# A change to a kernel

A Trainium2 kernel in raw Bass for eight cores. Each change is traced through the code before it is run; then its result is given, and at the end why.

## The inputs

From the reference program:

~~~python
kernel_name = 'mk_seq_postln_d1_jaxref_2048_4cf0e2'
def setup_inputs(seed: int = 0):
    np.random.seed(seed)
    _w = jnp.asarray
    def _L0_attn_setup():
        import jax, jax.numpy as jnp
        import numpy as np
        DIM = 2048
        H = 16
        KV = 4
        D = DIM // H
        G = H // KV
        ROPE_MAX = 2048
        def _rope_cache():
            inv_freq = 1.0 / 10000.0 ** (jnp.arange(0, D, 2, dtype=jnp.float32) / D)
            t = jnp.arange(ROPE_MAX, dtype=jnp.float32)
            freqs = jnp.einsum('i,j->ij', t, inv_freq)
            emb = jnp.concatenate([freqs, freqs], axis=-1)
            return (jnp.cos(emb)[None, None], jnp.sin(emb)[None, None])
        def _rotate_half(x):
            x1, x2 = jnp.split(x, 2, axis=-1)
            return jnp.concatenate([-x2, x1], axis=-1)
        key = jax.random.key(seed)
        ks = jax.random.split(key, 9)
        s = 0.02
        return {'x': jax.random.normal(ks[0], (2, 2048, DIM), dtype=jnp.float32), 'wq': jax.random.normal(ks[1], (DIM, DIM), dtype=jnp.float32) * s, 'bq': jax.random.normal(ks[2], (DIM,), dtype=jnp.float32) * s, 'wk': jax.random.normal(ks[3], (D * KV, DIM), dtype=jnp.float32) * s, 'bk': jax.random.normal(ks[4], (D * KV,), dtype=jnp.float32) * s, 'wv': jax.random.normal(ks[5], (D * KV, DIM), dtype=jnp.float32) * s, 'bv': jax.random.normal(ks[6], (D * KV,), dtype=jnp.float32) * s, 'wo': jax.random.normal(ks[7], (DIM, DIM), dtype=jnp.float32) * s, 'bo': jax.random.normal(ks[8], (DIM,), dtype=jnp.float32) * s}
    _L0_attn_in = _L0_attn_setup()
    def _L0_ffn_setup():
        import jax, jax.numpy as jnp
        import numpy as np
        QMAX = 127.0
        EPS = 1e-08
        def _quant_dequant(v, axis):
            scale = jnp.max(jnp.abs(v), axis=axis, keepdims=True) / QMAX
            scale = jnp.maximum(scale, EPS)
            q = jnp.clip(jnp.round(v / scale), -QMAX, QMAX)
            return q * scale
        def _ste(v, axis):
            return v + jax.lax.stop_gradient(_quant_dequant(v, axis) - v)
        key = jax.random.key(seed)
        k1, k2, k3 = jax.random.split(key, 3)
        H, I = (2048, 5632)
        x = jax.random.normal(k1, (4, 2048, H), dtype=jnp.float32)
        w_gate_up = jax.random.normal(k2, (2 * I, H), dtype=jnp.float32) * H ** (-0.5)
        w_down = jax.random.normal(k3, (H, I), dtype=jnp.float32) * I ** (-0.5)
        return {'x': x, 'w_gate_up': w_gate_up, 'w_down': w_down}
    _L0_ffn_in = _L0_ffn_setup()
    _d = {
        "L0_attn_x": _L0_attn_in["x"],
        "L0_attn_wq": _L0_attn_in["wq"],
        "L0_attn_bq": _L0_attn_in["bq"],
        "L0_attn_wk": _L0_attn_in["wk"],
        "L0_attn_bk": _L0_attn_in["bk"],
        "L0_attn_wv": _L0_attn_in["wv"],
        "L0_attn_bv": _L0_attn_in["bv"],
        "L0_attn_wo": _L0_attn_in["wo"],
        "L0_attn_bo": _L0_attn_in["bo"],
        "L0_ffn_w_gate_up": _L0_ffn_in["w_gate_up"],
        "L0_ffn_w_down": _L0_ffn_in["w_down"],
    }
    _x0 = _d["L0_attn_x"]
    _d["L0_attn_x"] = jax.random.normal(jax.random.fold_in(jax.random.key(seed), 1), (4, 4096, 2048), dtype=_x0.dtype)
    del _x0
    return _d
~~~

## The kernel

This version passes the check below. Parts that the changes do not touch are left out, as marked.

~~~python
import contextlib
import numpy as np
import ml_dtypes
import concourse.bass as bass
import concourse.mybir as mybir
from concourse.bass_utils import run_bass_kernel_spmd
F32 = mybir.dt.float32
BF16 = mybir.dt.bfloat16
F16 = mybir.dt.float16
I32 = mybir.dt.int32
AF = mybir.ActivationFunctionType
ALU = mybir.AluOpType
AX = mybir.AxisListType
# ... lines 14 to 16 left out
        self.S, self.C, self.I, self.H, self.KV, self.TG = (4096, 2048, 5632,
                                                            16, 4, 1024)
        self.T = self.S // 2
        self.D = 128
        self.NC = self.C // 128
# ... lines 22 to 24 left out
        self.NI = self.I // 128
        self.NT = self.T // 128
        self.G = self.H // self.KV
        self.NOB = self.C // 512
def host_consts(cfg):
    D, H, G, TG = cfg.D, cfg.H, cfg.G, cfg.TG
    half = D // 2
# ... lines 32 to 49 left out
def host_beta(cfg, core_half):
    NG, NS, T = cfg.NG, cfg.NS, cfg.T
# ... lines 52 to 70 left out
class Prog:
# ... lines 72 to 74 left out
    def op(self, eng, meth, *args, waits=(), inc=None, **kw):
# ... lines 76 to 78 left out
        self.ops[eng].append((meth, args, kw, tuple(waits), inc))
        return tot
    def wait(self, eng, sem, val):
        if val > 0:
            self.ops[eng].append(("__wait__", (sem, val), {}, (), None))
    def sem_inc(self, eng, sem, k=1):
        tot = sem.will(k)
        self.ops[eng].append(("__inc__", (sem, k), {}, (), None))
# ... lines 87 to 118 left out
def _build(cfg, collect=None, fix=None):
    nc = bass.Bass("TRN2", target_bir_lowering=False)
    S, T, C, I, H, KV, HD, TG = (cfg.S, cfg.T, cfg.C, cfg.I, cfg.H, cfg.KV,
                                cfg.D, cfg.TG)
    NC, NS, NG, NMIX, NI, NT, NOB, G4 = (cfg.NC, cfg.NS, cfg.NG, cfg.NMIX,
# ... lines 124 to 147 left out
    x2_d = dt("x2_d", [T, C], BF16, kind="Internal").ap()
    h_d = dt("h_d", [T // 512, 128, NI * 512], F32, kind="Internal").ap()
    w2T_d = dt("w2T_d", [NC, 128, I], BF16, kind="Internal").ap()
    P = Prog()
    es = contextlib.ExitStack()
    with es:
        _s = lambda nm: Sem(es, nc, nm)
        pe, ve, ac, gp, bar = (_s("pe"), _s("ve"), _s("ac"), _s("gp"),
                               _s("bar"))
        def V(meth, *a, w=(), **k):
            return (ve, P.op("vector", meth, *a, waits=w, inc=(ve, 1), **k))
        def A(out, in_, func, w=(), **k):
            k.setdefault("bias", 0.0)
            k.setdefault("scale", 1.0)
            return (ac, P.op("scalar", "activation", out, in_, func, waits=w,
                             inc=(ac, 1), **k))
        def M(meth, *a, w=(), last=False, **k):
            n = P.op("tensor", meth, *a, waits=w,
                     inc=(pe, 1) if last else None, **k)
            return (pe, n) if last else None
        def GO(meth, *a, w=(), **k):
            return (gp, P.op("gpsimd", meth, *a, waits=w, inc=(gp, 1), **k))
        def D(sem, out, in_, w=()):
            return (sem, P.op("sync", "dma_start", out=out, in_=in_, waits=w,
                              inc=(sem, 16)))
        def GD(sem, out, in_, w=()):
            return (sem, P.op("gpsimd", "dma_start", out=out, in_=in_,
                              waits=w, inc=(sem, 16)))
        def barrier():
            for eng in Prog.ENGS:
                P.sem_inc(eng, bar, 1)
            t = bar.n
            for eng in Prog.ENGS:
                P.wait(eng, bar, t)
        def bcast3(ap, n):
            return bass.AP(ap.tensor, ap.offset,
                           [[ap.ap[0][0], 128], [0, n], [1, ap.ap[-1][1]]])
        BASE = 16512
        R2 = 65536
        CO = 131072
        R3 = CO + 4960
        def at(name, off, cols, dtp):
            return nc.alloc_sbuf_tensor_at(name, [128, cols], dtp,
                                           offset=BASE + off)
        co = [CO]
        def const(name, cols, dtp, size):
            t = at(name, co[0], cols, dtp)
            co[0] += (cols * size + 31) // 32 * 32
            assert co[0] <= R3
            return t
        onesb = const("onesb", 128, BF16, 2)
        onesf32 = const("onesf32", 128, F32, 4)
        idf32 = const("idf32", 128, F32, 4)
        idf16 = const("idf16", 128, F16, 2)
        beta = const("beta_s", NG * NS, F32, 4)
        bqs = const("bqs", H, F32, 4)
        bk = const("bk_s", KV, F32, 4)
        kmx = const("kmx", KV * 8, F32, 4)
        k2m = const("k2m", KV, F32, 4)
        q2c = const("q2c", 4, F32, 4)
        betaM = [const(f"betaM{i}", NS, F32, 4) for i in range(2)]
        sx_all = const("sx_all", NT, F32, 4)
        s1a = const("s1a", 2 * NI, F32, 4)
        s2a = const("s2a", NC, F32, 4)
        sha = const("sha", NT, F32, 4)
        rra = const("rra", NT, F32, 4)
# ... lines 214 to 220 stand in the diff
              for i in range(2)]
        pV = nc.alloc_psum_tensor("pV", [128, 1024], F32)
        pM = nc.alloc_psum_tensor("pM", [128, 1024], F32)
        half = lambda t, i: t[:, i * 512:(i + 1) * 512]
        xo = at("xo", 0, 32768, BF16)
        k_fm = at("k_fm", R2, KV * S, BF16)
        v_tm = at("v_tm", R2 + 32768, NS * KVD, BF16)
        stg = [at(f"stg{i}", R3 + i * 8192, 2048, F32) for i in range(3)]
        wkb = at("wkb_s", R3 + 24576, 8192, BF16)
        wvb = at("wvb_s", R3 + 40960, 8192, BF16)
        bvb = at("bvb", R3 + 57344, KVD, F32)
        tree_s = [at(f"tree{i}", R3 + i * 4096, 2048, BF16) for i in range(4)]
        pvraw = at("pvraw", R3 + 16384, TG, F32)
        rcp = at("rcp", R3 + 20480, TG, F32)
        ato = [at(f"ato{i}", R3 + 24576 + i * 2048, TG, BF16)
               for i in range(2)]
        pring = at("pring", R3 + 28672, 12 * TG, BF16)
        wqb = [at("wq0", R3 + 59392, 2048, BF16),
               at("wq1", R3 + 53248, 2048, BF16)]
        qpre = at("qpre", R3 + 63488, TG, BF16)
        qh = [at("qh0", R3 + 65536, TG, BF16), at("qh1", R3 + 57344, TG, BF16)]
        sq = at("sq", R3 + 67584, TG, BF16)
        mask = at("mask_s", R3 + 69632, TG, BF16)
        rts = at("rts_s", R3 + 71680, H * HD, BF16)
        wo = at("wo_s", 0, NC * C, BF16)
        xqT = at("xqT", R2, NC * T, BF16)
        xt = [at(f"xt{i}", R3 + 28672 + i * 8192, C, F32) for i in range(2)]
        bob = at("bob", R3 + 45056, C, F32)
        ati = [at("ati0", R3 + 59392, 2048, BF16),
               at("ati1", R3 + 53248, 2048, BF16)]
        q16 = [at("q160", R3 + 63488, C, F16), at("q161", R3 + 67584, C, F16)]
        x2b = at("x2b", R3 + 71680, C, BF16)
        wraw = ([at("wraw0", R3, C, F32)] +
                [at(f"wraw{i}", (i - 1) * 8192, C, F32) for i in (1, 2, 3)])
        wq16 = [at("wqh0", R3 + 8192, C, F16), at("wqh1", R3 + 28672, C, F16)]
        wT = [[at("wT00", R3 + 12288, C, BF16), at("wT01", R3 + 16384, C, BF16)],
              [at("wT10", R3 + 32768, C, BF16), at("wT11", R3 + 36864, C, BF16)]]
        rowb = at("rowb", R3 + 20480, T, F32)
        hmax = at("hmax", R3 + 40960, T, F32)
        w2Ts = at("w2Ts", R3 + 49152, I, BF16)
        sg = [at(f"sgl{i}", R3 + 60416 + i * 2048, 512, F32) for i in range(2)]
        hab = [at(f"hab{i}", R3 + 64512 + i * 2048, 512, F32)
               for i in range(2)]
        hst = [at(f"hst{i}", R3 + 68608 + i * 2048, 512, F32)
               for i in range(4)]
        w2raw = at("w2raw", 24576, I, F32)
        w2q16 = at("w2q16", 47104, I, F16)
        gt = [at(f"gt{i}", 58368 + i * 2048, 512, F32) for i in range(2)]
        ldc = _s("ldc")
        t_ob = V("memset", onesb[:], 1.0)
        t_o = V("memset", onesf32[:], 1.0)
        t_c = V("memset", c1536[:], 1536.0)
        t_eps = V("memset", ceps[:], 1e-5)
        D(ldc, bk[:], bk_d)
        D(ldc, bqs[:], bq_d)
        D(ldc, beta[:], beta_d)
        n_c = D(ldc, bvb[:], bass.AP(bv_d.tensor, bv_d.offset,
                                     [[0, 128], [1, KVD]]))
        lst = [_s(f"lst{i}") for i in range(3)]
        lwq = [_s("lwq0"), _s("lwq1")]
        sc_n = 0
        st_free = {}
        def stage(src, cast_eng, dst, w=()):
            nonlocal sc_n
            i = sc_n % 3
            sc_n += 1
            ld = D(lst[i], stg[i][:], src,
# ... lines 288 to 313 left out
        n_id = D(ldr, idf16[:], idh_d)
# ... lines 315 to 323 left out
        banks = [half(pS[0], 0), half(pS[0], 1), half(pS[1], 0),
# ... lines 325 to 404 left out
        def q_pre(n):
            h = n % H
            qs[n] = A(qpre[:], pM[:], AF.Identity, bias=bqs[:, h:h + 1],
                      scale=128.0 ** -0.5, w=[q_mm[n], t_bq])
            m_free[0] = m_free[1] = [qs[n]]
        def q_rot(n):
            h = n % H
            tok = None
            for th in range(2):
                tok = M("matmul", half(pM, th), rts[:, h * 128:(h + 1) * 128],
                        qpre[:, th * 512:(th + 1) * 512], start=True,
                        stop=True, w=[qs[n], n_id] + m_free[th],
                        last=(th == 1))
# ... lines 418 to 445 left out
        for o in range(8):
# ... lines 447 to 452 left out
            if o == 0:
                bs = [(bn + i) % 6 for i in range(4)]
                tk = {}
# ... lines 456 to 496 left out
        t = V("tensor_reduce", k2m[:], kmx[:].rearrange("p (k o) -> p k o",
                                                        k=KV),
              axis=AX.X, op=ALU.max, w=[kmx_t])
# ... lines 500 to 514 left out
        def scores(k):
# ... lines 516 to 525 left out
            for th in range(2):
                s_tok[k] = M("matmul", half(pS[k % 2], th),
# ... lines 528 to 530 left out
                             last=(th == 1))
        def exps(k):
# ... lines 533 to 540 left out
            e_tok[k] = A(slot(k), pS[k % 2][:], AF.Exp,
                         bias=betaM[n % 2][:, kb:kb + 1], w=w)
# ... lines 543 to 632 left out
        def load_at(tt, w):
            g = tt // 8
            src = at_d[g].rearrange("h p t -> p h t")[
                :, :, (tt % 8) * 128:(tt % 8 + 1) * 128]
            at_ld[tt] = D(lat[tt % 2],
                          ati[tt % 2][:].rearrange("p (h t) -> p h t", t=128),
                          src, w=list(w) + [at_st[g * H + H - 2],
# ... lines 640 to 711 left out
        def transposes(srcs, first):
# ... lines 713 to 717 left out
            for j, s in enumerate(srcs):
                tok = M("transpose", ps[:, j * 128:(j + 1) * 128], s,
                        idf16[:], w=w if j == 0 else (),
                        last=(j == len(srcs) - 1))
            return b, ps, tok
        wld, quant_t, sc_t, rc_t = {}, {}, {}, {}
        wtr_t, wt_ev, mm_done = {}, {}, {}
# ... lines 725 to 748 left out
        def quant(r, w=()):
            if r >= 2 * NI:
                return
            b = qbuf(r)
            wl = list(w) + ([wtr_t[q_user[b]]] if b in q_user else [])
            quant_t[r] = A(wq16[b][:], wraw[rbuf(r)][:], AF.Identity,
                           bias=c1536[:], scale=qsc[:, 4 + r % 4:5 + r % 4],
                           w=[rc_t[r], t_c, wld[r]] + wl)
            q_user[b] = r
            if r >= 2:
                load_w(r + 4)
        def w_transposes(p, k, w=()):
            if not 0 <= p < NI:
                return
            r, hf = 2 * p + k // 2, k % 2
            b, ps, tok = transposes(
                [wq16[qbuf(r)][:, (hf * 8 + j) * 128:(hf * 8 + j + 1) * 128]
                 for j in range(8)], [quant_t[r], n_id])
            wtr_t[r] = tok
            t = V("tensor_scalar",
                  wT[p % 2][r % 2][:, hf * 1024:(hf + 1) * 1024], ps, 1536.0,
                  None, ALU.subtract,
                  w=[tok] + list(w) + ([mm_done[p - 2]] if p >= 2 else []))
            trb["ev"][b] = t
            wt_ev[p, k] = t
        xev = {}
        def x_transposes(tt):
            for hf in range(2):
                b, ps, tok = transposes(
                    [q16[tt % 2][:, (hf * 8 + j) * 128:(hf * 8 + j + 1) * 128]
                     for j in range(8)], [qx_t[tt], n_id])
                q16_rd[tt] = tok
                o = xqT[:, hf * 8 * T + tt * 128:]
                dst = bass.AP(o.tensor, o.offset,
                              [[o.ap[0][0], 128], [T, 8], [1, 128]])
                t = V("tensor_scalar", dst,
                      ps.rearrange("p (k c) -> p k c", k=8), 1536.0, None,
                      ALU.subtract, w=[tok])
                trb["ev"][b] = t
                xev[tt] = t
        def row_of(cols, dst, tmp, wcol, ps, wps):
            tr = None
            for j in range(4):
                t1 = V("tensor_scalar", tmp[:, j * 128:(j + 1) * 128],
                       onesf32[:], cols[j], None, ALU.mult,
                       w=[t_o] + (list(wcol) if j == 0 else []))
            for j in range(4):
                tr = M("transpose", ps[:, j * 128:(j + 1) * 128],
                       tmp[:, j * 128:(j + 1) * 128], idf32[:],
                       w=[t1, n_id] + list(wps) if j == 0 else (),
                       last=(j == 3))
            return tr, V("tensor_copy", dst, ps[:, 0:512], w=[tr])
        t_row, sx_t = {}, {}
        tr_prev = []
        def x_row(k, tmp, ps, w):
            nonlocal tr_prev
            tr, t_row[k] = row_of(
                [sx_all[:, k * 4 + j:k * 4 + j + 1] for j in range(4)],
                rowb[:, k * 512:(k + 1) * 512], tmp,
                [sx_t[k * 4 + 3]] + list(w) + tr_prev, ps,
                [pv_cp[NH - 1]] + tr_prev)
            tr_prev = [tr, t_row[k]]
        y_ev = {}
        rows_tmp = at("rows_tmp", R3 + 12288, 512, F32)
        load_xt(0)
        load_xt(1)
        for tt in range(NT):
            for ob in range(NOB):
                bank = banks[ob]
                tok = None
                w = [at_ld[tt], wo_ld]
                w += [y_ev[tt - 1, ob]] if tt else [e_tok[NK - 1],
                                                   e_tok[NK - 2]]
                for h in range(H):
                    tok = M("matmul", bank, ati[tt % 2][:, h * 128:(h + 1) * 128],
                            wo[:, h * C + ob * 512:h * C + (ob + 1) * 512],
                            start=(h == 0), stop=(h == H - 1),
                            w=w if h == 0 else (), last=(h == H - 1))
                y = xt[tt % 2]
                y_ev[tt, ob] = V("tensor_tensor",
                                 y[:, ob * 512:(ob + 1) * 512], bank,
                                 y[:, ob * 512:(ob + 1) * 512], ALU.add,
                                 w=[tok, xb_t[tt]])
                t = V("bn_stats", bst[:, ob * 6:(ob + 1) * 6],
                      y[:, ob * 512:(ob + 1) * 512], w=[y_ev[tt, ob]])
                if ob == 2:
                    if tt:
                        x_transposes(tt - 1)
                        if tt % 4 == 0:
                            x_row(tt // 4 - 1, rows_tmp, half(pV, 0),
                                  [norm_t[NH - 1]])
                    if tt == 14:
                        w_transposes(0, 0)
                        w_transposes(0, 1)
                    if tt == 15:
                        w_transposes(0, 2)
                        w_transposes(0, 3)
            wo_mm = tok
            t = V("bn_aggr", lnst[:, 0:2],
                  bst[:].rearrange("p (a b) -> p a b", b=6), w=[t])
            t = A(lnst[:, 2:3], lnst[:, 1:2], AF.Sqrt, bias=ceps[:],
                  w=[t, t_eps])
            t = V("reciprocal", lnst[:, 3:4], lnst[:, 2:3], w=[t])
            tn = V("tensor_scalar", y[:], y[:], lnst[:, 0:1], lnst[:, 3:4],
                   ALU.subtract, ALU.mult, w=[t])
            t = V("reduce_max", lnw[:, 0:1], y[:], axis=AX.X,
                  apply_absolute_value=True, w=[tn])
            sx_t[tt] = V("tensor_scalar", sx_all[:, tt:tt + 1], lnw[:, 0:1],
                         1.0 / 127.0, 1e-8, ALU.mult, ALU.max, w=[t])
            t = V("reciprocal", lnw[:, 1 + tt % 2:2 + tt % 2],
                  sx_all[:, tt:tt + 1],
                  w=[sx_t[tt]] + ([qx_t[tt - 2]] if tt >= 2 else []))
            qx_t[tt] = A(q16[tt % 2][:], y[:], AF.Identity, bias=c1536[:],
                         scale=lnw[:, 1 + tt % 2:2 + tt % 2],
                         w=[t, tn, t_c] +
                         ([q16_rd[tt - 2]] if tt >= 2 else []))
            x2c_t[tt] = A(x2b[:], y[:], AF.Identity,
                          w=[tn] + ([x2_st[tt - 1]] if tt else []))
            xt_free[tt] = [x2c_t[tt], qx_t[tt]]
            x2_st[tt] = D(sx2, x2_d[tt * 128:(tt + 1) * 128, :], x2b[:],
                          w=[x2c_t[tt]])
            if tt + 2 < NT:
                load_at(tt + 2, [wo_mm])
            load_xt(tt + 2)
            if tt == 0:
                sums(NH - 1)
                for part in range(4):
                    recip(NH - 1, part)
# ... lines 877 to 879 left out
            if tt == 13:
                absmax(0)
                quant(0)
                load_w(1)
            if tt == 14:
                absmax(1)
                quant(1)
        lw2 = _s("lw2")
        sp_w2 = _s("sp_w2")
        sp_h4 = [_s(f"sp_h{i}") for i in range(4)]
        w2ld, w2quant_t = {}, {}
        def load_w2(b):
            if b < NC:
                w2ld[b] = D(lw2, w2raw[:], w2_d[b * 128:(b + 1) * 128, :],
                            w=[w2quant_t[b - 1]] if b else [wo_mm])
# ... lines 895 to 899 left out
        xr = [xt_free[NT - 2][0], xt_free[NT - 1][0], x2_st[NT - 1]]
        t_hz = V("memset", hmax[:], 0.0, w=xr + [(gp, gp.n)])
        w2rc, w2tr, w2store = {}, {}, {}
        def w2_absmax(b, part):
            q = qsc[:, 8 + part:9 + part]
            HI = I // 2
            t = V("reduce_max", q, w2raw[:, part * HI:(part + 1) * HI],
                  axis=AX.X, apply_absolute_value=True, w=[w2ld[b]])
            if part:
                t = V("tensor_tensor", qsc[:, 10:11], qsc[:, 8:9],
                      qsc[:, 9:10], ALU.max, w=[t])
                t = V("tensor_scalar", s2a[:, b:b + 1], qsc[:, 10:11],
                      1.0 / 127.0, 1e-8, ALU.mult, ALU.max, w=[t])
                w2rc[b] = V("reciprocal", qsc[:, 11:12], s2a[:, b:b + 1],
                            w=[t] + ([w2quant_t[b - 1]] if b else []))
        def w2_quant(b):
            w2quant_t[b] = A(w2q16[:], w2raw[:], AF.Identity, bias=c1536[:],
                             scale=qsc[:, 11:12],
                             w=[w2rc[b], w2ld[b]] +
                             ([w2tr[b - 1]] if b else []))
            load_w2(b + 1)
        def w2_batch(b, j):
            n = min(8, NI - j * 8)
            bk, ps, tok = transposes(
                [w2q16[:, (j * 8 + i) * 128:(j * 8 + i + 1) * 128]
                 for i in range(n)], [w2quant_t[b]])
            w2tr[b] = tok
            w = [tok]
            if j == 0:
                w += [w2store[b - 1]] if b else [wo_mm, q16_rd[NT - 1]]
            t = V("tensor_scalar", w2Ts[:, j * 1024:j * 1024 + n * 128],
                  ps[:, 0:n * 128], 1536.0, None, ALU.subtract, w=w)
            trb["ev"][bk] = t
            if j == (NI - 1) // 8:
                w2store[b] = D(sp_w2, w2T_d[b], w2Ts[:], w=[t])
# ... lines 935 to 951 stand in the diff
                         ALU.mult,
                         w=[silu_t[s], sc_t[2 * p + 1]] +
                         ([hs_t[s - 4], hmo[s - 4]] if s >= 4 else
                          xr + tr_prev + [q16_rd[NT - 1]]))
            hs_t[s] = D(sp_h4[s % 4], h_d[k][:, p * 512:(p + 1) * 512],
                        hst[s % 4][:], w=[stt_t[s]])
            ab_t = A(hab[s % 2][:], hst[s % 4][:], AF.Abs,
                     w=[stt_t[s]] + ([hmo[s - 2]] if s >= 2 else []))
            hm_t[k] = V("tensor_tensor", hmax[:, k * 512:(k + 1) * 512],
# ... lines 961 to 968 stand in the diff
            elif s == 1:
                absmax(3)
                quant(3, xr)
            elif s == 2:
                w_transposes(1, 0, xr)
                w_transposes(1, 1)
                quant(4)
# ... lines 976 to 987 stand in the diff
                absmax(2 * (p + 2))
            if k == 3:
                absmax(2 * (p + 2) + 1)
            if s >= 1:
                finish_h(s - 1)
            wm = [wt_ev[p, 1], wt_ev[p, 3], t_row.get(k, t_hz)]
            if s >= 3:
                wm.append(stt_t[s - 3])
            else:
                wm += [y_ev[NT - 1, 3], t_row[2 if s == 0 else 3]]
            if p == 0:
                wm.append(xev[k * 4 + 3])
            tok = None
            for gu in range(2):
                for c in range(NC):
                    tok = M("matmul", pGU[s % 3][:, gu * 512:(gu + 1) * 512],
                            wT[p % 2][gu][:, c * 128:(c + 1) * 128],
                            xqT[:, c * T + k * 512:c * T + (k + 1) * 512],
                            start=(c == 0), stop=(c == NC - 1),
                            w=wm if gu == 0 and c == 0 else (),
                            last=(c == NC - 1))
            if k == 3:
                mm_done[p] = tok
            if s == 0:
                x_transposes(NT - 1)
                x_row(3, hst[0], half(pV, 0), xr + [q16_rd[NT - 1]])
            gt_t[s] = V("tensor_tensor", gt[s % 2][:], pGU[s % 3][:, 0:512],
                        rowb[:, k * 512:(k + 1) * 512], ALU.mult,
                        w=[tok] + ([silu_t[s - 2]] if s >= 2 else []))
            silu_t[s] = A(sg[s % 2][:], gt[s % 2][:], AF.Silu,
# ... lines 1018 to 1198 stand in the diff
            P.wait("sync", so_[i], so_[i].n)
        blk = es.enter_context(nc.Block())
        @blk.sync
        def _(e):
            P.replay("sync", e, nc, collect, fix)
        @blk.tensor
        def _(e):
            P.replay("tensor", e, nc, collect, fix)
        @blk.vector
        def _(e):
            P.replay("vector", e, nc, collect, fix)
        @blk.scalar
        def _(e):
            P.replay("scalar", e, nc, collect, fix)
        @blk.gpsimd
        def _(e):
            P.replay("gpsimd", e, nc, collect, fix)
    return nc
def build(cfg):
    m = {}
    _build(cfg, collect=m)
    return _build(cfg, fix=m)
def make_in_maps(cfg, x, wq, bq_, wk, bk_, wv, bv_, wo, bo_, w1, w2,
                 n_cores=8):
    consts = host_consts(cfg)
# ... lines 1224 to 1229 left out
    shared = dict(
        wqb=cc(f(wq).T.reshape(16, 128, cfg.H, cfg.D).transpose(2, 1, 0, 3)
# ... lines 1232 to 1234 left out
        bqT=cc(f(bq_).reshape(cfg.H, cfg.D).T),
        bkT=cc(f(bk_).reshape(cfg.KV, cfg.D).T),
# ... lines 1237 to 1239 left out
    for c in range(n_cores):
        b, hf = divmod(c, 2)
        r = hf * cfg.T
        xrot = np.roll(x[b], -r, axis=0)
        xb = xrot.reshape(8, 512, 4, 4, 128).transpose(0, 2, 4, 3, 1)
        in_maps.append(dict(shared, xb=cc(xb.reshape(8, 4, 128, 2048)),
                            x_own=cc(x[b, r:r + cfg.T]),
                            beta=host_beta(cfg, hf)))
    return in_maps
def kernel(L0_attn_x, L0_attn_wq, L0_attn_bq, L0_attn_wk, L0_attn_bk,
# ... lines 1250 to 1257 left out
    res = run_bass_kernel_spmd(nc, in_maps, core_ids=list(range(8)))
    B = x.shape[0]
    outs = np.empty((B, cfg.S, cfg.C), dtype=np.float32)
    for c in range(8):
        b, half = divmod(c, 2)
        outs[b, half * cfg.T:(half + 1) * cfg.T] = res.results[c]["out"]
    return outs
~~~

## The check

Each version is built for the chip and then run in the instruction-level simulator with its race detector on. The run must end, and the outputs must be finite and agree with the reference within bounds. A version can fail by a data race, a semaphore race, a deadlock, NaN or inf, wrong values, a read of memory that it has not written, or a refusal by the build. The simulator fills memory that was never written with NaN and refuses most reads of bytes that still belong to an earlier tile.

## Change 1, to the kernel above

~~~diff
--- before.py
+++ after.py
@@ -214,7 +214,7 @@
         qsc = const("qsc", 16, F32, 4)
         c1536 = const("c1536", 1, F32, 4)
         ceps = const("ceps", 1, F32, 4)
-        bst = const("bst", 24, F32, 4)
+        bst = const("bst", 96, F32, 4)
         lnst = const("lnst", 8, F32, 4)
         lnw = const("lnw", 8, F32, 4)
         pS = [nc.alloc_psum_tensor(f"pS{i}", [128, 1024], F32)
@@ -935,17 +935,17 @@
         NST = 4 * NI
         w2plan = {}
         for b in range(NC):
-            s0 = (NST - 14) * b // NC
+            s0 = (NST - 24) * b // NC
             for i, f in enumerate(
                     [lambda b=b: w2_absmax(b, 0), lambda b=b: w2_absmax(b, 1),
                      lambda b=b: w2_quant(b)] +
                     [lambda b=b, j=j: w2_batch(b, j)
                      for j in range((NI + 7) // 8)]):
-                w2plan.setdefault(s0 + 4 + i, []).append(f)
+                w2plan.setdefault(s0 + 4 + i + (i > 2), []).append(f)
         silu_t, gt_t, stt_t, hm_t, hs_t, hmo = {}, {}, {}, {}, {}, {}
         pGU = [pS[0], pS[1], pV]
         def finish_h(s):
-            p, k = divmod(s, 4)
+            p, k = steps[s]
             stt_t[s] = V("scalar_tensor_tensor", hst[s % 4][:],
                          pGU[s % 3][:, 512:1024],
                          s1a[:, 2 * p + 1:2 * p + 2], sg[s % 2][:], ALU.mult,
@@ -961,8 +961,138 @@
                         hab[s % 2][:], hmax[:, k * 512:(k + 1) * 512],
                         ALU.max, w=[ab_t, hm_t.get(k, t_hz)])
             hmo[s] = hm_t[k]
+        HI2 = NI // 2
+        HW = HI2 * 128
+        MAGIC = 12582912.0
+        lsl = [_s(f"lsl{i}") for i in range(3)]
+        lhr = [_s("lhr0"), _s("lhr1")]
+        lx2 = [_s(f"lx2{i}") for i in range(6)]
+        so_ = [_s(f"so{i}") for i in range(4)]
+        slab = [at("slab0", 0, HI2 * 512, BF16),
+                at("slab1", R2, HI2 * 512, BF16),
+                at("slab2", R2 + 22528, HI2 * 512, BF16)]
+        hraw = [at("hraw0", 24576, HW, F32), at("hraw1", 35840, HW, F32)]
+        hq = [[at(f"hq{i}{j}", o, HW, BF16) for j, o in enumerate(oo)]
+              for i, oo in enumerate(((47104, R3), (52736, R3 + 5632),
+                                      (R3 + 49152, R3 + 28672),
+                                      (R3 + 54784, R3 + 34304),
+                                      (R2 + 45056, R2 + 50688)))]
+        x2c = [at(f"x2c{i}", 58368 + i * 1024, 512, BF16) for i in range(6)]
+        rtmp = at("rtmp", 22528, 512, F32)
+        yt = [at(f"yt{i}", o, C, F32)
+              for i, o in enumerate((R2 + 56320, R3 + 12288, R3 + 60416,
+                                     R3 + 40960))]
+        s2row = at("s2row", R3 + 68608, C, F32)
+        pY = banks
+        pX = [half(pM, 0), half(pM, 1)]
+        seq = [(tg, ob, hf) for tg in range(NT // 4) for ob in range(NOB)
+               for hf in range(2)]
+        sl_ld, sl_free = {}, {}
+        def load_slab(n, w=()):
+            if n >= len(seq):
+                return
+            _, ob, hf = seq[n]
+            w = list(w) + ([sl_free[n - 3]] if n >= 3 else [])
+            for b in range(4):
+                sl_ld[n] = D(lsl[n % 3],
+                             slab[n % 3][:, b * HW:(b + 1) * HW],
+                             w2T_d[ob * 4 + b][:, hf * HW:(hf + 1) * HW],
+                             w=w if b == 0 else ())
+        hseq = [(tg * 4 + j, hf) for tg in range(NT // 4) for hf in range(2)
+                for j in range(4)]
+        hr_ld, hr_free = {}, {}
+        def load_h(n, w=()):
+            if n >= 2 * NT:
+                return
+            tt, hf = hseq[n]
+            src = h_d[tt // 4].rearrange("p (i t) -> p i t", t=512)
+            hr_ld[n] = D(lhr[n % 2],
+                         hraw[n % 2][:].rearrange("p (i t) -> p i t", t=128),
+                         src[:, hf * HI2:(hf + 1) * HI2,
+                             (tt % 4) * 128:(tt % 4 + 1) * 128],
+                         w=list(w) + ([hr_free[n - 2]] if n >= 2 else []))
+        t_rr, t_sh = {}, {}
+        px_free = [[], []]
+        tmp_rd = []
+        def h_scale(g4):
+            px = pX[0]
+            tk = None
+            for j in range(4):
+                tt = g4 * 4 + j
+                tk = M("transpose", px[:, j * 128:(j + 1) * 128],
+                       hmax[:, tt * 128:(tt + 1) * 128], idf32[:],
+                       w=[hm_t[g4]] + px_free[0] if j == 0 else (),
+                       last=(j == 3))
+            c0, c1 = g4 * 4, g4 * 4 + 4
+            t = V("tensor_reduce", qsc[:, 0:4],
+                  px[:, 0:512].rearrange("p (k c) -> p k c", k=4), axis=AX.X,
+                  op=ALU.max, w=[tk] + [t_rr[g] for g in t_rr])
+            px_free[0] = [t]
+            t = V("tensor_tensor", qsc[:, 4:8], qsc[:, 0:4],
+                  sx_all[:, c0:c1], ALU.mult, w=[t])
+            t = V("tensor_scalar", sha[:, c0:c1], qsc[:, 4:8], 1.0 / 127.0,
+                  1e-8, ALU.mult, ALU.max, w=[t])
+            t = V("reciprocal", qsc[:, 8:12], sha[:, c0:c1], w=[t])
+            t_sh[g4] = V("tensor_tensor", rra[:, c0:c1], qsc[:, 8:12],
+                         sx_all[:, c0:c1], ALU.mult, w=[t])
+        def scale_row(cols, dst, w):
+            nonlocal tmp_rd
+            t1 = None
+            for j in range(4):
+                t1 = V("tensor_scalar", rtmp[:, j * 128:(j + 1) * 128],
+                       onesf32[:], cols[j], None, ALU.mult,
+                       w=[t_o] + list(w) + tmp_rd if j == 0 else ())
+            tr = None
+            for j in range(4):
+                tr = M("transpose", pX[1][:, j * 128:(j + 1) * 128],
+                       rtmp[:, j * 128:(j + 1) * 128], idf32[:],
+                       w=[t1, n_id] + px_free[1] if j == 0 else (),
+                       last=(j == 3))
+            tmp_rd = [tr]
+            t = V("tensor_copy", dst, pX[1], w=[tr])
+            px_free[1] = [t]
+            return t
+        def h_row(g4):
+            t_rr[g4] = scale_row(
+                [rra[:, g4 * 4 + j:g4 * 4 + j + 1] for j in range(4)],
+                rowb[:, g4 * 512:(g4 + 1) * 512], [t_sh[g4], quant_t[87]])
+        hq_t, hq_rd = {}, {}
+        def quant_h(n, w=()):
+            if n >= 2 * NT:
+                return
+            tt, hf = hseq[n]
+            hr = hraw[n % 2]
+            t = V("tensor_tensor",
+                  hr[:].rearrange("p (i t) -> p i t", t=128),
+                  hr[:].rearrange("p (i t) -> p i t", t=128),
+                  bcast3(rowb[:, tt * 128:(tt + 1) * 128], HI2),
+                  ALU.mult, w=[hr_ld[n], t_rr[tt // 4]])
+            hr_free[n] = V("tensor_scalar", hq[tt % 5][hf][:], hr[:], MAGIC,
+                           MAGIC, ALU.add, ALU.subtract,
+                           w=[t] + list(w) +
+                           ([hq_rd[tt - 5, hf]] if tt >= 5 else []))
+            hq_t[tt, hf] = hr_free[n]
+            load_h(n + 2)
+        def ffn2_early(e):
+            if e == 0:
+                load_slab(0, [quant_t[87], w2store[NC - 1]])
+            if e == 3:
+                w = [hs_t[s] for s in range(NST - 9, NST - 5)]
+                w += [hs_t[s] for s in range(NST - 13, NST - 9)]
+                load_h(0, w + [w2quant_t[NC - 1]])
+                load_h(1)
+                h_scale(0)
+            if e == 4:
+                h_row(0)
+            if e in (5, 6, 7):
+                quant_h(e - 5, [w2tr[NC - 1], w2store[NC - 1]])
+        steps = [divmod(i, 4) for i in range(NST)]
+        L = NI - 1
+        steps[-8:] = [(L - 1, 0), (L - 1, 1), (L, 0), (L, 1),
+                      (L - 1, 2), (L, 2), (L - 1, 3), (L, 3)]
         for s in range(NST):
-            p, k = divmod(s, 4)
+            p, k = steps[s]
+            e = s - (NST - 8)
             if s == 0:
                 absmax(2)
                 quant(2)
@@ -976,12 +1106,19 @@
             elif s == 3:
                 w_transposes(1, 2)
                 w_transposes(1, 3)
-            else:
+            elif e < 0:
                 if k == 2:
                     quant(2 * (p + 2))
                 if k == 0:
                     quant(2 * (p + 1) + 1)
                 w_transposes(p + 1, k)
+            elif e == 0:
+                quant(2 * L + 1)
+                w_transposes(L, 0)
+                w_transposes(L, 1)
+            elif e == 1:
+                w_transposes(L, 2)
+                w_transposes(L, 3)
             for f in w2plan.get(s, ()):
                 f()
             if k == 1:
@@ -1018,181 +1155,110 @@
                           scale=s1a[:, 2 * p:2 * p + 1],
                           w=[gt_t[s], sc_t[2 * p]] +
                           ([stt_t[s - 2]] if s >= 2 else []))
+            if e >= 0:
+                ffn2_early(e)
         finish_h(NST - 1)
-        for i in range(4):
-            P.wait("sync", sp_h4[i], sp_h4[i].n)
-        P.wait("sync", sp_w2, sp_w2.n)
-        P.wait("vector", ve, ve.n)
-        P.wait("scalar", ac, ac.n)
-        P.wait("tensor", pe, pe.n)
-        barrier()
-        HI2 = NI // 2
-        lsl = [_s(f"lsl{i}") for i in range(3)]
-        lhr = [_s("lhr0"), _s("lhr1")]
-        lx2 = [_s("lx20"), _s("lx21")]
-        so_ = [_s(f"so{i}") for i in range(4)]
-        slab = [at(f"slab{i}", i * 22528, HI2 * 512, BF16) for i in range(3)]
-        hq = [at(f"hq{i}", 67584 + i * 11264, I, BF16) for i in range(5)]
-        x2t_ = [at("x2s0", 123904, C, BF16), at("x2s1", R3 + 16384, C, BF16)]
-        yt = [at(f"yt{i}", R3 + o, C, F32)
-              for i, o in enumerate((0, 8192, 49152, 57344))]
-        hraw = [at("hraw0", R3 + 28672, I // 2, F32),
-                at("hraw1", R3 + 65536, I // 2, F32)]
-        pY = [half(pS[0], 0), half(pS[0], 1), half(pS[1], 0), half(pS[1], 1),
-              half(pV, 0), half(pV, 1)]
-        pX = [half(pM, 0), half(pM, 1)]
-        MAGIC = 12582912.0
-        seq = [(tg, ob, hf) for tg in range(NT // 4) for ob in range(NOB)
-               for hf in range(2)]
-        sl_ld, sl_free = {}, {}
-        def load_slab(n):
-            if n >= len(seq):
-                return
-            _, ob, hf = seq[n]
-            w = [sl_free[n - 3]] if n >= 3 else []
-            for b in range(4):
-                sl_ld[n] = D(lsl[n % 3],
-                             slab[n % 3][:, b * HI2 * 128:(b + 1) * HI2 * 128],
-                             w2T_d[ob * 4 + b][:, hf * HI2 * 128:
-                                               (hf + 1) * HI2 * 128],
-                             w=w if b == 0 else ())
-        hr_ld, hr_free = {}, {}
-        def load_h(n):
-            if n >= 2 * NT:
-                return
-            tt, hf = divmod(n, 2)
-            src = h_d[tt // 4].rearrange("p (i t) -> p i t", t=512)
-            hr_ld[n] = D(lhr[n % 2],
-                         hraw[n % 2][:].rearrange("p (i t) -> p i t", t=128),
-                         src[:, hf * HI2:(hf + 1) * HI2,
-                             (tt % 4) * 128:(tt % 4 + 1) * 128],
-                         w=[hr_free[n - 2]] if n >= 2 else ())
-        load_h(0)
-        load_h(1)
-        load_slab(0)
-        load_slab(1)
+        ffn1_mm = tok
+        h_all = [hs_t[s] for s in range(NST - 4, NST)]
+        load_slab(1, [ffn1_mm])
         load_slab(2)
-        t_rr = {}
-        tr_last = []
-        for g4 in range(NT // 4):
-            px = pX[0]
-            tk = None
-            for j in range(4):
-                tt = g4 * 4 + j
-                tk = M("transpose", px[:, j * 128:(j + 1) * 128],
-                       hmax[:, tt * 128:(tt + 1) * 128], idf32[:],
-                       w=([tr_last[1]] if tr_last else []) if j == 0 else (),
-                       last=(j == 3))
-            c0, c1 = g4 * 4, g4 * 4 + 4
-            t = V("tensor_reduce", qsc[:, 0:4],
-                  px[:, 0:512].rearrange("p (k c) -> p k c", k=4), axis=AX.X,
-                  op=ALU.max, w=[tk])
-            tl = t
-            t = V("tensor_tensor", qsc[:, 4:8], qsc[:, 0:4],
-                  sx_all[:, c0:c1], ALU.mult, w=[t])
-            t = V("tensor_scalar", sha[:, c0:c1], qsc[:, 4:8], 1.0 / 127.0,
-                  1e-8, ALU.mult, ALU.max, w=[t])
-            t = V("reciprocal", qsc[:, 8:12], sha[:, c0:c1], w=[t])
-            t = V("tensor_tensor", rra[:, c0:c1], qsc[:, 8:12],
-                  sx_all[:, c0:c1], ALU.mult, w=[t])
-            tr, t_rr[g4] = row_of(
-                [rra[:, c0 + j:c0 + j + 1] for j in range(4)],
-                rowb[:, g4 * 512:(g4 + 1) * 512], yt[0],
-                [t] + tr_last, pX[1], tr_last)
-            tr_last = [tr, tl, t_rr[g4]]
-        t_s2 = {}
-        for g4 in range(NOB):
-            tr, t_s2[g4] = row_of(
-                [s2a[:, g4 * 4 + j:g4 * 4 + j + 1] for j in range(4)],
-                hmax[:, g4 * 512:(g4 + 1) * 512], yt[0], tr_last,
-                pX[1], tr_last)
-            tr_last = [tr, t_s2[g4]]
-        hq_t = {}
-        hq_rd = {}
-        def quant_h(tt):
-            for hf in range(2):
-                n = 2 * tt + hf
-                hr = hraw[n % 2]
-                t = V("tensor_tensor",
-                      hr[:].rearrange("p (i t) -> p i t", t=128),
-                      hr[:].rearrange("p (i t) -> p i t", t=128),
-                      bcast3(rowb[:, tt * 128:(tt + 1) * 128], HI2),
-                      ALU.mult, w=[hr_ld[n], t_rr[tt // 4]])
-                hr_free[n] = V("tensor_scalar",
-                               hq[tt % 5][:, hf * HI2 * 128:
-                                          (hf + 1) * HI2 * 128], hr[:], MAGIC,
-                               MAGIC, ALU.add, ALU.subtract,
-                               w=[t] + ([hq_rd[tt - 5]] if tt >= 5 else []))
-                hq_t[tt] = hr_free[n]
-                load_h(n + 2)
+        quant_h(3)
+        quant_h(4, [wtr_t[86], quant_t[87]])
+        quant_h(5)
+        quant_h(6, [ffn1_mm])
+        quant_h(7)
+        xseq = [(tg * 4 + j, ob) for tg in range(NT // 4)
+                for ob in range(NOB) for j in range(4)]
         x2_ld, x2_free = {}, {}
-        def load_x2(tt):
-            if tt < NT:
-                x2_ld[tt] = D(lx2[tt % 2], x2t_[tt % 2][:],
-                              x2_d[tt * 128:(tt + 1) * 128, :],
-                              w=[x2_free[tt - 2]] if tt >= 2 else ())
-        load_x2(0)
-        load_x2(1)
-        for tt in range(5):
-            quant_h(tt)
-        ev_t, out_t, ev_n = {}, {}, 0
-        y_free = {}
-        def layer_norm(tt, w):
+        def load_x2(n):
+            if n < len(xseq):
+                tt, ob = xseq[n]
+                x2_ld[n] = D(lx2[n % 6], x2c[n % 6][:],
+                             x2_d[tt * 128:(tt + 1) * 128,
+                                  ob * 512:(ob + 1) * 512],
+                             w=[x2_free[n - 6]] if n >= 6 else [ffn1_mm])
+        for n in range(6):
+            load_x2(n)
+        ev_t, y_free, bn_t, t_s2 = {}, {}, {}, {}
+        xn = 0
+        qn = 8
+        def evict(tt, ob, bank, tok):
+            nonlocal xn
+            y = yt[tt % 4][:, ob * 512:(ob + 1) * 512]
+            w = [tok, t_s2[ob]]
+            if ob == 0:
+                w += [y_free[tt - 4]] if tt >= 4 else h_all + px_free[0]
+            t = V("scalar_tensor_tensor", y, bank, sha[:, tt:tt + 1],
+                  s2row[:, ob * 512:(ob + 1) * 512], ALU.mult, ALU.mult, w=w)
+            ev = t
+            t = V("tensor_tensor", y, y, x2c[xn % 6][:], ALU.add,
+                  w=[t, x2_ld[xn]])
+            x2_free[xn] = t
+            load_x2(xn + 6)
+            xn += 1
+            c = (tt % 4) * 24 + ob * 6
+            bn_t[tt] = V("bn_stats", bst[:, c:c + 6], y, w=[t])
+            return ev
+        def layer_norm(tt):
             y = yt[tt % 4]
-            t = V("tensor_tensor", y[:], y[:], x2t_[tt % 2][:], ALU.add,
-                  w=[x2_ld[tt]] + w)
-            x2_free[tt] = t
-            load_x2(tt + 2)
-            for j in range(4):
-                t1 = V("bn_stats", bst[:, j * 6:(j + 1) * 6],
-                       y[:, j * 512:(j + 1) * 512], w=[t])
-            t1 = V("bn_aggr", lnst[:, 0:2],
-                   bst[:].rearrange("p (a b) -> p a b", b=6), w=[t1])
-            t2 = A(lnst[:, 2:3], lnst[:, 1:2], AF.Sqrt, bias=ceps[:],
-                   w=[t1, t_eps])
-            t3 = V("reciprocal", lnst[:, 3:4], lnst[:, 2:3], w=[t2])
-            t4 = V("tensor_scalar", y[:], y[:], lnst[:, 0:1], lnst[:, 3:4],
-                   ALU.subtract, ALU.mult, w=[t3])
+            c = (tt % 4) * 24
+            l = lnst[:, (tt % 2) * 4:(tt % 2 + 1) * 4]
+            t = V("bn_aggr", l[:, 0:2],
+                  bst[:, c:c + 24].rearrange("p (a b) -> p a b", b=6),
+                  w=[bn_t[tt]] + ([y_free[tt - 2]] if tt >= 2 else []))
+            t = A(l[:, 2:3], l[:, 1:2], AF.Sqrt, bias=ceps[:], w=[t, t_eps])
+            t = V("reciprocal", l[:, 2:3], l[:, 2:3], w=[t])
+            t = V("scalar_tensor_tensor", l[:, 3:4], l[:, 0:1], -1.0,
+                  l[:, 2:3], ALU.mult, ALU.mult, w=[t])
+            t = A(y[:], y[:], AF.Identity, bias=l[:, 3:4], scale=l[:, 2:3],
+                  w=[t])
             y_free[tt] = D(so_[tt % 4], out_d[tt * 128:(tt + 1) * 128, :],
-                           y[:], w=[t4])
+                           y[:], w=[t])
+        ev_n = 0
         for n, (tg, ob, hf) in enumerate(seq):
             for t4 in range(4):
                 tt = tg * 4 + t4
                 bank = pY[(ev_n + t4) % 6]
                 w = [sl_ld[n]] if t4 == 0 else []
+                if ob == 0:
+                    w.append(hq_t[tt, hf])
                 if hf == 0:
-                    if ob == 0:
-                        w.append(hq_t[tt])
                     if ev_n + t4 >= 6:
                         w.append(ev_t[ev_n + t4 - 6])
+                    else:
+                        w += [stt_t[NST - 1], stt_t[NST - 2], stt_t[NST - 3]]
                 tok = None
                 for i in range(HI2):
-                    ii = hf * HI2 + i
                     o = slab[n % 3][:, i * 128:]
                     mv = bass.AP(o.tensor, o.offset,
-                                 [[o.ap[0][0], 128], [HI2 * 128, 4], [1, 128]])
+                                 [[o.ap[0][0], 128], [HW, 4], [1, 128]])
                     tok = M("matmul", bank,
-                            hq[tt % 5][:, ii * 128:(ii + 1) * 128], mv,
+                            hq[tt % 5][hf][:, i * 128:(i + 1) * 128], mv,
                             start=(hf == 0 and i == 0),
                             stop=(hf == 1 and i == HI2 - 1),
                             w=w if i == 0 else (), last=(i == HI2 - 1))
                 if t4 == 3:
                     sl_free[n] = tok
                     load_slab(n + 3)
+                if ob == NOB - 1:
+                    hq_rd[tt, hf] = tok
                 if hf == 1:
-                    ev_t[ev_n + t4] = V(
-                        "scalar_tensor_tensor",
-                        yt[t4][:, ob * 512:(ob + 1) * 512], bank,
-                        sha[:, tt:tt + 1], hmax[:, ob * 512:(ob + 1) * 512],
-                        ALU.mult, ALU.mult,
-                        w=[tok, t_s2[ob]] +
-                        ([y_free[tt - 4]] if tt >= 4 and ob == 0 else
-                         tr_last))
-                    if ob == NOB - 1:
-                        hq_rd[tt] = tok
-                        if tt + 5 < NT:
-                            quant_h(tt + 5)
-                        layer_norm(tt, [ev_t[ev_n + t4]])
+                    ev_t[ev_n + t4] = evict(tt, ob, bank, tok)
+                if ob == NOB - 1 and tg + 1 < NT // 4:
+                    quant_h(qn)
+                    qn += 1
+                if ob == NOB - 1 and hf == 1:
+                    layer_norm(tt)
+                if n == 0:
+                    if t4 < 3:
+                        h_scale(t4 + 1)
+                        h_row(t4 + 1)
+                if n == 0 and t4 == 3:
+                    for g4 in range(NOB):
+                        t_s2[g4] = scale_row(
+                            [s2a[:, g4 * 4 + j:g4 * 4 + j + 1]
+                             for j in range(4)],
+                            s2row[:, g4 * 512:(g4 + 1) * 512], h_all)
             if hf == 1:
                 ev_n += 4
         for i in range(4):
~~~

### Trace

1. The hunks in order.
 - `bst` grows from 24 to 96 fp32 columns in the const area.
 - `w2plan` uses `NST - 24`, with one extra step before the batches. `finish_h` takes `p, k` from `steps`.
 - New SBUF views: `slab`, `hraw`, `hq`, `x2c`, `rtmp`, `yt`, `s2row`, laid over FFN1 buffers. `pY = banks`, `pX` = halves of `pM`. New semaphores `lx2[0..5]`. Helpers `h_scale`, `h_row`, `quant_h`, `ffn2_early`.
 - The last eight FFN1 steps are permuted. `quant(87)` stays at e=0, and the transposes of pair 43 move to e=0 and e=1.
 - The waits and barrier between FFN1 and FFN2 are removed. FFN2 eviction, LayerNorm and the x2 loads are rewritten.

2. Const space. 256+512+512+256 for the first four, `beta` 256 (NG=2, NS=32), `bqs` 64, `bk` 32, `kmx` 128, `k2m` 32, `q2c` 32, `betaM` 256, `sx_all` 64, `s1a` 352, `s2a` 64, `sha` 64, `rra` 64, `qsc` 64, `c1536` 32, `ceps` 32, `bst` 384, `lnst` 32, `lnw` 32. The sum is 3520, under 4960, so the `assert co[0] <= R3` holds. `s2row` ends at 16512 + 136032 + 76800 = 229344, within 229376.

3. Who reads `bst`? The new `layer_norm` reads `bst[:, c:c + 24]`, which matches the four `bn_stats` writes of `evict`. The attention-output loop is in no hunk. It writes `bst[:, ob * 6:(ob + 1) * 6]` for ob 0..3, columns 0..23, and then runs `V("bn_aggr", lnst[:, 0:2], bst[:].rearrange("p (a b) -> p a b", b=6), w=[t])`. Before the change `bst[:]` was 24 columns, giving a=4. Now it is 96 columns, giving a=16.

4. Are columns 24..95 written before that read at tt=0? The printed writers of `bst` are this loop (0..23) and `evict`, which runs only in FFN2. The const area from CO to R3 carries no overlay: `xqT` ends at R2+65536 = 131072 = CO, and the later views start at R3. The unprinted lines are unchanged and served a 24-column tensor, so they could not address column 24 by name. The 72 columns therefore hold the simulator's NaN fill. Twelve of the sixteen groups have NaN counts, means and variances, so `lnst[:, 0:2]` becomes NaN, then `Sqrt`, `reciprocal`, and `y` by `ALU.subtract, ALU.mult`. `x2b` and `q16` inherit it. This happens at tt=0 on every schedule.

5. The w2 schedule. For b=15, s0 = 152*15//16 = 142; absmax is at 146 and 147, quant at 148, batches at 150..155. The last store is emitted before s=168, so `w2store[NC - 1]` exists at e=0. When starts are 9 apart, `w2_batch(b, 5)` and `w2_absmax(b+1, 0)` share a step with b's function first, and every lookup is defined.

6. The permuted steps. `steps[-8:]` covers (42,0..3) and (43,0..3) once each. `quant(86)` comes at p=41, k=2, and `quant(87)` at e=0. The transposes of 43 wait `mm_done[41]`, set at s=167. (43,0) at e=2 finds `wt_ev[43, 1]` and `wt_ev[43, 3]`.

7. The early scale. `h_scale(0)` at e=3 waits `hm_t[0]`, emitted by `finish_h(170)` for (43,0), the last k=0 step. That vector token follows the evictions of the final weight transposes, which guards `pM`. It also follows `ab_t`, after `quant(87)` on ScalarE, so overwriting `qsc[4:8]` is ordered. The Trainium skill's PSUM page describes the ScalarE and VectorE queues as strict FIFO. `h_row(0)` at e=4 overwrites `rowb[:, 0:512]`; its last FFN1 reader, at e=2, precedes the vector work leading to `tr`, and the copy waits `tr`.

8. The early loads. `load_h(0)` waits stores 167..170, covering all k=0 stores, and `w2quant_t[15]` for the `w2raw` bytes. Each `sp_h4` semaphore is serial because `stt_t[s]` waits `hs_t[s - 4]`. Slab 0 waits `quant_t[87]` and the last w2 store. Slabs 1 and 2 lie over `xqT`, behind `ffn1_mm` on sync.

9. `x2c` overlaps `gt`. Can `load_x2(0)`, waiting only `ffn1_mm`, overwrite `gt` before the last Silu reads it? On sync it follows the `hs_t[175]` DMA, whose issue waited `stt_t[175]`, which waited `silu_t[175]`. That wait closes the question.

10. `hq` slots. `quant_h(4)` waits `wtr_t[86]` and `quant_t[87]`, and `quant_h(6)` waits `ffn1_mm`. In tg=0, ob=3, `quant_h(9)` is (5,0) and needs `hq_rd[0, 0]`, set one trip earlier. In tg=1, (8,0) needs `hq_rd[3, 0]`, and (9,0) needs `hq_rd[4, 0]`. The final calls reach n=31.

11. Eviction. `yt[3]` lies over `hmax`; the tt=3 eviction waits `px_free[0]` from `h_scale(3)`, emitted in n=0. `s2row` lies over `hst` and waits `h_all`. The first six accumulation groups wait `stt_t[175]`. `banks[3]` onward is not printed, so its last entries are not judged. The new LayerNorm computes y*r - mean*r, and its `lnst` half is freed by `y_free[tt - 2]`. No further fault appears.

12. Every wait names an instruction emitted earlier, so the printed lines show no cycle. The certain fault is the widened `bst` against the unchanged `bst[:]` in the attention-output LayerNorm, met long before FFN2. Its cause is a never-written read. Because the simulator fills those bytes with NaN, the forecast is that NaN surfaces at this `bn_aggr` and spreads; reporting it as an unwritten read is the nearest alternative.

Verdict before the run: it produces NaN or inf (chance of passing: 3 in 100).

### Result

The version read memory that it had not written, or went out of bounds.

~~~text
RuntimeError: Attempt to read data for sbuf tensor bst_63 (id: 26) accessed memory that's partially uninitialized
~~~

## Trying a fix

Steps 3 and 4 of the trace found this fault: `bst_63` in the message is the const tensor `bst`, now 96 columns, and the attention-output `bn_aggr` still reads `bst[:]` after only columns 0 to 23 were written. That read needs the bound 0:24; the widening itself serves `evict`.

~~~diff
--- before.py
+++ after.py
@@ -846,5 +846,5 @@
             wo_mm = tok
             t = V("bn_aggr", lnst[:, 0:2],
-                  bst[:].rearrange("p (a b) -> p a b", b=6), w=[t])
+                  bst[:, 0:24].rearrange("p (a b) -> p a b", b=6), w=[t])
             t = A(lnst[:, 2:3], lnst[:, 1:2], AF.Sqrt, bias=ceps[:],
                   w=[t, t_eps])
~~~

The four `bn_stats` writes cover exactly columns 0 to 23, so the bounded `bn_aggr` reads only written bytes and gets its original four groups back. No space or semaphore count changes. The remaining risk is a second fault in the rewritten FFN1 to FFN2 handover, which this early error hid: overlays such as `hq`, `x2c` and `yt` now rest on individual waits instead of a barrier. Steps 5 to 11 traced most of them without finding one. Chance of passing: 72 in 100.

The patched version passed the check.

The patched version passed, which confirms the cause; it was not run on a chip. The patch cures the fault: `bn_aggr` again takes only the four groups written just before it. It keeps the whole change, adds no wait and gives up no overlap. The other printed `bn_aggr`, in `layer_norm`, is already bounded by `c:c + 24`, so no other place needs mending. The pass bears on the FFN2 handover only as this one run exercised it.

## Why change 1 failed

The deciding rule, that memory may not be read before it is written, comes from the check. Before the change, the width of `bst`, 24 columns, protected the whole-tensor read. By the code, a chip would be harmed too (not run): `bn_aggr` would fold twelve groups of leftover bytes into `lnst[:, 0:2]`, and the normalisation of `y` uses them.

The trace in hindsight. The trace found the right cause, but the outcome it named was not the one that came: NaN was forecast, while the run stopped on the unwritten read. Steps 3 and 4 decided the case, and their counts hold.

Step 12 is false in "NaN surfaces at this `bn_aggr` and spreads": the simulator refused the read, and the message reports no NaN. Step 4 is false in the same way where it lets `lnst[:, 0:2]` become NaN and has `x2b` and `q16` inherit it: the refused read gave no value to pass on.

Step 2 takes NG=2 and NS=32 from left-out lines, and step 11 leaves the later `banks` entries unjudged. The failing run says nothing about steps 5 to 11. The patched version keeps the code that they trace and passes the check, which does not settle the chip.

To carry over. When a change enlarges a shared scratch tensor for a new use, find every older whole-tensor read such as `bst[:]` and compare its new extent with what has been written before it. Where the simulator checks for unwritten memory, expect it to stop at that read.
